# Graph-conv and layernorm kernel: split-float32r node projection, per-slot transpose buffers, and adjacency transposes started during the mix phase

A Trainium2 kernel in raw Bass, reviewed for correctness before it was run.

## The reference

~~~python
import numpy as np
import jax
import jax.numpy as jnp
def _softmax(x, axis=-1):
    return jax.nn.softmax(x, axis=axis)
def _gelu(x):
    return jax.nn.gelu(x, approximate=True)
def _silu(x):
    return jax.nn.silu(x)
def _sigmoid(x):
    return jax.nn.sigmoid(x)
def _layernorm(x, axis=-1, eps=1e-05):
    m = jnp.mean(x, axis=axis, keepdims=True)
    v = jnp.var(x, axis=axis, keepdims=True)
    return (x - m) / jnp.sqrt(v + eps)
def _scatter_add(tgt, idx, src, axis=0):
    return tgt.at[idx].add(src)
def _segment_sum(src, seg, n):
    return jax.ops.segment_sum(src, seg, n)
kernel_name = 'mk_adj_resnorm_d1_adj_r2_32e0d1'
def setup_inputs(seed: int=0):
    np.random.seed(seed)
    _w = jnp.asarray
    def _rec_inputs():
        import jax
        import jax.numpy as jnp
        _gk = jax.random.key(seed)
        x = -8.776e-05 + 1 * jax.random.normal(jax.random.fold_in(_gk, 1), (8192, 128), jnp.float32)
        _a = jax.random.bernoulli(jax.random.fold_in(_gk, 2), 0.000244141, (8192, 8192))
        _a = jnp.logical_or(_a, jnp.eye(8192, dtype=bool))
        _af = _a.astype(jnp.float32)
        _af = _af * jax.random.uniform(jax.random.fold_in(_gk, 3), (8192, 8192), jnp.float32, 0.05, 1)
        adj = _af
        return (x, adj)
    x, adj = _rec_inputs()
    def _L0_gnn_setup():
        import jax, jax.numpy as jnp
        import numpy as np
        N = 10000
        D = 128
        F = 128
        K = F // 8
        key = jax.random.key(seed)
        k1, k2, k3, k4, k5 = jax.random.split(key, 5)
        h = jax.random.normal(k1, (N, D), dtype=jnp.float32)
        adj = jax.random.uniform(k2, (N, N), dtype=jnp.float32)
        W1 = jax.random.normal(k3, (D, K), dtype=jnp.float32) * 0.05
        W2 = jax.random.normal(k4, (K, D, F), dtype=jnp.float32) * 0.05
        b = jax.random.normal(k5, (K, F), dtype=jnp.float32) * 0.05
        return {'h': h, 'adj': adj, 'W1': W1, 'W2': W2, 'b': b}
    _L0_gnn_all = _L0_gnn_setup()
    _L0_gnn_in = {k: v for k, v in _L0_gnn_all.items() if k in ('W1', 'W2', 'b')}
    del _L0_gnn_all
    return {'x': x, 'adj': adj, 'L0_gnn_W1': _L0_gnn_in['W1'], 'L0_gnn_W2': _L0_gnn_in['W2'], 'L0_gnn_b': _L0_gnn_in['b']}
def reference(x, adj, L0_gnn_W1, L0_gnn_W2, L0_gnn_b):
    import jax
    import jax.numpy as jnp
    def _L0_gnn_ref(h, adj, W1, W2, b):
        import jax, jax.numpy as jnp
        import numpy as np
        N = 10000
        D = 128
        F = 128
        K = F // 8
        node = h @ W1
        hw = jnp.einsum('nc,kcf->nkf', h, W2)
        x = jnp.einsum('nk,nkf->nf', node, hw)
        x = adj @ x
        x = x + node @ b
        return jax.nn.relu(x)
    x = _layernorm(x + _L0_gnn_ref(x, adj, L0_gnn_W1, L0_gnn_W2, L0_gnn_b), axis=-1)
    return x
_drawn_inputs = setup_inputs
def setup_inputs(seed=0):
    import zlib
    import numpy as np
    out = dict(_drawn_inputs(seed))
    spreads = {}
    factors = {}
    for name, (base, spread) in spreads.items():
        noise = np.random.default_rng([zlib.crc32(name.encode()), seed]).standard_normal(out[name].shape)
        drawn = base * np.exp(spread * noise) if base else spread * noise
        out[name] = jnp.asarray(drawn.astype(out[name].dtype))
    for name, factor in factors.items():
        out[name] = (out[name] * factor).astype(out[name].dtype)
    return out
~~~

## The kernel before

This version passed the check below.

~~~python
from contextlib import ExitStack
import concourse.bass as bass
from concourse import mybir
F32 = mybir.dt.float32
F32R = mybir.dt.float32r
ALU = mybir.AluOpType
ACT = mybir.ActivationFunctionType
P = 128
SQ = 32
NG = P // SQ
ROWS = 512
RG = ROWS // SQ
QT = ROWS // P
COLS = 1024
GC = COLS // NG
TC = COLS // P
HT = TC // 2
SPLIT = 5
LOP = 4
NATIVE = TC - SPLIT
ARING = 4
TRING = 2
SRING = 8
EPS = 1e-05
def graph_norm_kernel(nc, x, adj, W1, W2, b, out):
    N, D = x.shape
    K, _, F = W2.shape
    CH = N // COLS
    NB = N // ROWS
    KB = 512 // F
    KG = K // KB
    ORDER = (0, 2, 1, 3)
    KA = K // 2
    KV = K - KA
    SUMS = 2
    FOLDS = 2
    assert D == P and F == P and N % COLS == 0 and NB % 2 == 0
    assert KG == len(ORDER) and KA == 8 and LOP == SPLIT - 1
    assert (SPLIT * CH) % SRING == 0 and CH % ARING == 0 and CH % TRING == 0
    adj_v = adj.rearrange("(n r i) (c g j) -> n c g i r j", r=RG, i=SQ, c=CH, g=NG)
    x_cols = x.rearrange("(c g t i) d -> c g i t d", g=NG, t=TC, i=SQ)
    x_rows = x.rearrange("(n q p) d -> n p q d", q=QT, p=P)
    out_rows = out.rearrange("(n q p) d -> n p q d", q=QT, p=P)
    node_dram = nc.dram_tensor("node_transposed", [K, N], F32).ap()
    node_store_v = node_dram.rearrange("k (c g h i) -> c h k g i", g=NG, h=2, i=HT * SQ)
    node_load_v = node_dram.rearrange("k (n i) -> n k i", i=ROWS)
    with ExitStack() as ctx:
        def sem(name):
            return ctx.enter_context(nc.semaphore(name))
        def sb(name, shape, dtype=F32, scope=ctx):
            return scope.enter_context(nc.sbuf_tensor(name, shape, dtype))
        a_ring = sb("a_ring", [P, ARING, RG, GC])
        mix_hi = sb("mix_hi", [P, CH, SPLIT, F], F32R)
        mix_lo = sb("mix_lo", [P, CH, SPLIT, F], F32R)
        mix_f32 = sb("mix_f32", [P, CH, NATIVE, F])
        b_sb = sb("b_sb", [K, F])
        ones = sb("ones", [P, P])
        ident = sb("ident", [P, P])
        eps_sb = sb("eps_sb", [P, 1])
        nodeT = sb("nodeT", [K, 2, NG, HT * SQ])
        node_blk = sb("node_blk", [K, 2, ROWS])
        x_blk = sb("x_blk", [P, 2, QT, D])
        relu_sb = sb("relu_sb", [P, ROWS])
        y_sb = sb("y_sb", [P, QT, F])
        o_sb = sb("o_sb", [P, QT, F])
        stats = sb("stats", [P, QT, 6])
        mv = sb("mv", [P, QT, 2])
        std = sb("std", [P, QT])
        rstd = sb("rstd", [P, QT])
        with ExitStack() as early:
            w2_sb = sb("w2_sb", [P, K, F], scope=early)
            w2_hi = sb("w2_hi", [P, K, F], F32R, early)
            w2_lo = sb("w2_lo", [P, K, F], F32R, early)
            w1_sb = sb("w1_sb", [P, K], scope=early)
            xc = sb("xc", [P, 2, HT, D], scope=early)
            xT = sb("xT", [P, 2, HT, P], scope=early)
            xT_hi = sb("xT_hi", [P, 2, HT, P], F32R, early)
            xT_lo = sb("xT_lo", [P, 2, HT, P], F32R, early)
            node = sb("node", [P, 2, HT, K], scope=early)
            scaled = sb("scaled", [P, 2, KA, F], scope=early)
            folded_sum = sb("folded_sum", [P, 2, 2, F], scope=early)
            part = sb("part", [P, 2, 2, F], scope=early)
            mix_raw = sb("mix_raw", [P, SPLIT, F], scope=early)
        t_ring = sb("t_ring", [P, TRING, TC, ROWS])
        hi_ring = sb("hi_ring", [P, SRING, ROWS], F32R)
        lo_ring = sb("lo_ring", [P, SRING, ROWS], F32R)
        bank = [ctx.enter_context(nc.psum_tensor(f"bank{i}", [P, 512], F32)) for i in range(7)]
        acc = bank[0:2]
        prod = bank[0:4]
        turned_x = bank[4]
        node_ps = bank[5]
        nodeT_ps = bank[6]
        turned_o = bank[6]
        w1_in = sem("w1_in")
        w2_in = sem("w2_in")
        ones_set = sem("ones_set")
        ident_set = sem("ident_set")
        w2_hi_done = sem("w2_hi_done")
        w2_lo_done = sem("w2_lo_done")
        x_in = [sem(f"x_in{h}") for h in range(2)]
        x_turned = sem("x_turned")
        xT_copied = sem("xT_copied")
        xT_hi_done = sem("xT_hi_done")
        xT_lo_done = sem("xT_lo_done")
        node_done = sem("node_done")
        nodeT_copied = sem("nodeT_copied")
        node_copied = sem("node_copied")
        node_stored = [sem(f"node_stored{h}") for h in range(2)]
        prod_done = sem("prod_done")
        scaled_done = sem("scaled_done")
        folded = sem("folded")
        added = sem("added")
        summed = sem("summed")
        mix_lo_done = sem("mix_lo_done")
        mix_hi_done = sem("mix_hi_done")
        a_in = [sem(f"a_in{s}") for s in range(ARING)]
        transposed = sem("transposed")
        hi_done = sem("hi_done")
        lo_pool = sem("lo_pool")
        lo_dve = sem("lo_dve")
        native_used = sem("native_used")
        split_used = sem("split_used")
        node_in = [sem(f"node_in{s}") for s in range(2)]
        xb_in = [sem(f"xb_in{s}") for s in range(2)]
        acc_done = sem("acc_done")
        relu_done = sem("relu_done")
        o_turned = sem("o_turned")
        y_done = sem("y_done")
        stats_done = sem("stats_done")
        mv_done = sem("mv_done")
        std_done = sem("std_done")
        rstd_done = sem("rstd_done")
        normed = sem("normed")
        out_stored = sem("out_stored")
        UPC = 2
        def load_adj(eng, blk, c, groups):
            s = c % ARING
            for g in groups:
                eng.dma_start(a_ring[SQ * g:SQ * (g + 1), s], adj_v[blk, c, g]).then_inc(a_in[s], 16)
        def load_x_chunk(eng, c):
            for h in range(2):
                for g in range(NG):
                    eng.dma_start(xc[SQ * g:SQ * (g + 1), h],
                                  x_cols[c, g, :, HT * h:HT * (h + 1), :]).then_inc(x_in[h], 16)
        def next_chunk(blk, c):
            return (blk, c + ARING) if c + ARING < CH else (blk + 1, c + ARING - CH)
        TILES = TC * CH
        block = ctx.enter_context(nc.Block())
        @block.sync
        def _(sp):
            load_x_chunk(sp, 0)
            sp.dma_start(w1_sb[:], W1).then_inc(w1_in, 16)
            sp.dma_start(w2_sb[:], W2.rearrange("k c f -> c k f")).then_inc(w2_in, 16)
            sp.dma_start(b_sb[:], b).then_inc(w2_in, 16)
            def store_node(c, h):
                sp.wait_ge(nodeT_copied, 2 * c + h + 1)
                sp.dma_start(node_store_v[c, h], nodeT[:, h]).then_inc(node_stored[h], 16)
            def turn_over(c):
                sp.wait_ge(x_turned, 2 * c)
                load_x_chunk(sp, c)
                for h in range(2):
                    store_node(c - 1, h)
            turn_over(1)
            for c in range(ARING):
                load_adj(sp, 0, c, (0, 1))
            with sp.Fori(2, CH) as c:
                turn_over(c)
            for h in range(2):
                store_node(CH - 1, h)
            for h in range(2):
                sp.wait_ge(node_stored[h], 16 * CH)
            def store_out(blk):
                sp.wait_ge(normed, blk + 1)
                sp.dma_start(out_rows[blk], o_sb[:]).then_inc(out_stored, 16)
            def step(blk, par, first, last):
                for c in range(CH):
                    if not (last and c + ARING >= CH):
                        sp.wait_ge(transposed, UPC * (CH * blk + c + 1))
                        load_adj(sp, *next_chunk(blk, c), (0, 1))
                    if c == 0:
                        if not first:
                            sp.wait_ge(acc_done, blk - 1)
                        sp.dma_start(node_blk[:, par], node_load_v[blk]).then_inc(node_in[par], 16)
                    if c == 3:
                        if not first:
                            sp.wait_ge(y_done, blk - 1)
                        sp.dma_start(x_blk[:, par], x_rows[blk]).then_inc(xb_in[par], 16)
                    if c == CH - 1 and not (first and par == 0):
                        store_out(blk - 1)
            for par in range(2):
                step(par, par, True, False)
            with sp.Fori(1, NB // 2 - 1) as pair:
                for par in range(2):
                    step(2 * pair + par, par, False, False)
            for par in range(2):
                step(NB - 2 + par, par, False, par == 1)
            store_out(NB - 1)
            sp.wait_ge(out_stored, 16 * NB)
        @block.gpsimd
        def _(pool):
            nc.gpsimd.memset(eps_sb[:], EPS)
            nc.gpsimd.memset(ones[:], 1.0).then_inc(ones_set, 1)
            pool.wait_ge(ones_set, 1)
            nc.gpsimd.affine_select(out=ident[:], in_=ones[:], compare_op=ALU.is_equal, fill=0.0, base=0,
                                    pattern=[[-1, P]], channel_multiplier=1).then_inc(ident_set, 1)
            def lo_of_x(c, h, first):
                u = 2 * c + h
                pool.wait_ge(xT_hi_done, u + 1)
                if not first:
                    pool.wait_ge(prod_done, KG * HT * (u - 1))
                nc.gpsimd.tensor_tensor(xT_lo[:, h], xT[:, h], xT_hi[:, h], ALU.subtract).then_inc(xT_lo_done, 1)
            def fold(c, t, first):
                tile = TC * c + t
                par = t % 2
                sc = scaled[:, par]
                pool.wait_ge(scaled_done, KA * (tile + 1))
                nc.gpsimd.tensor_tensor(sc[:, 0:4], sc[:, 0:4], sc[:, 4:8], ALU.add).then_inc(folded, 1)
                pool.wait_ge(folded, FOLDS * tile + 1)
                if not (first and t < 2):
                    pool.wait_ge(summed, SUMS * (tile - 1))
                nc.gpsimd.tensor_tensor(folded_sum[:, par], sc[:, 0:2], sc[:, 2:4], ALU.add).then_inc(folded, 1)
            def fold_chunk(c, first, last):
                for t in range(TC):
                    if t % HT == 1 and not (last and t > HT):
                        h = 1 - t // HT
                        lo_of_x(c + t // HT, h, first and h == 1)
                    fold(c, t, first)
                pool.wait_ge(mix_hi_done, c + 1)
                nc.gpsimd.tensor_tensor(mix_lo[:, c], mix_raw[:], mix_hi[:, c], ALU.subtract).then_inc(mix_lo_done, 1)
            lo_of_x(0, 0, True)
            fold_chunk(0, True, False)
            with pool.Fori(1, CH - 1) as c:
                fold_chunk(c, False, False)
            fold_chunk(CH - 1, False, True)
            pool.wait_ge(summed, SUMS * TILES)
            pool.wait_ge(mix_lo_done, CH)
            def step(blk):
                for c in range(CH):
                    for t in range(LOP):
                        u = CH * blk + c
                        i = SPLIT * u + t
                        s = (SPLIT * c + t) % SRING
                        pool.wait_ge(hi_done, i + 1)
                        if not (isinstance(i, int) and i < SRING):
                            pool.wait_ge(split_used, i - SRING + 1)
                        nc.gpsimd.tensor_tensor(lo_ring[:, s], t_ring[:, c % TRING, t], hi_ring[:, s],
                                                ALU.subtract).then_inc(lo_pool, 1)
            step(0)
            with pool.Fori(1, NB) as blk:
                step(blk)
        @block.scalar
        def _(act):
            def copy_x(c, h, first):
                u = 2 * c + h
                act.wait_ge(x_turned, u + 1)
                if not first:
                    act.wait_ge(prod_done, KG * HT * (u - 1))
                    act.wait_ge(xT_lo_done, u - 1)
                nc.scalar.copy(xT[:, h].rearrange("p t n -> p (t n)"), turned_x[:]).then_inc(xT_copied, 1)
            def hi_of_x(c, h):
                act.wait_ge(xT_copied, 2 * c + h + 1)
                nc.scalar.copy(xT_hi[:, h], xT[:, h]).then_inc(xT_hi_done, 1)
            def copy_node(c, h, first):
                u = 2 * c + h
                act.wait_ge(node_done, u + 1)
                if not first:
                    act.wait_ge(scaled_done, KA * HT * (u - 1))
                    act.wait_ge(added, KV * HT * (u - 1))
                nc.scalar.copy(node[:, h].rearrange("p t k -> p (t k)"),
                               node_ps[:, 0:HT * K]).then_inc(node_copied, 1)
            def copy_nodeT(c, h, first):
                act.wait_ge(node_done, 2 * c + h + 1)
                if not first:
                    act.wait_ge(node_stored[h], 16 * c)
                nc.scalar.copy(nodeT[:, h].rearrange("k g (t i) -> k t g i", t=HT),
                               nodeT_ps[0:K, :].rearrange("k (t g i) -> k t g i", t=HT, g=NG)
                               ).then_inc(nodeT_copied, 1)
            def hi_of_mix(c):
                act.wait_ge(summed, SUMS * (TC * c + SPLIT))
                nc.scalar.copy(mix_hi[:, c], mix_raw[:]).then_inc(mix_hi_done, 1)
            def scale_bank(c, t, q, first):
                tile = TC * c + t
                h, par = t // HT, t % 2
                if t % HT == 0:
                    act.wait_ge(node_copied, 2 * c + h + 1)
                if not (first and t < 2):
                    act.wait_ge(folded, FOLDS * (tile - 1))
                act.wait_ge(prod_done, KG * tile + ORDER.index(q) + 1)
                for k in range(KB * q, KB * (q + 1)):
                    nc.scalar.activation(scaled[:, par, k], prod[q][:, F * (k % KB):F * (k % KB + 1)],
                                         ACT.Copy, scale=node[:, h, t % HT, k:k + 1]).then_inc(scaled_done, 1)
            def scale_chunk(c, first, last):
                for t in range(TC):
                    scale_bank(c, t, 0, first)
                    h = 1 - t // HT
                    nxt = (c + t // HT, h)
                    more = not (last and h == 0)
                    other = first and h == 1
                    if more and t % HT == 1:
                        hi_of_x(*nxt)
                    if more and t % HT == 2:
                        copy_node(*nxt, other)
                    if t == TC - 1:
                        hi_of_mix(c)
                    scale_bank(c, t, 1, first)
                    if more and t % HT == 0:
                        copy_x(*nxt, other)
                    if more and t % HT == 2:
                        copy_nodeT(*nxt, other)
            copy_x(0, 0, True)
            hi_of_x(0, 0)
            act.wait_ge(w2_in, 32)
            for q in ORDER:
                nc.scalar.copy(w2_hi[:, KB * q:KB * (q + 1)], w2_sb[:, KB * q:KB * (q + 1)]).then_inc(w2_hi_done, 1)
            copy_node(0, 0, True)
            copy_nodeT(0, 0, True)
            scale_chunk(0, True, False)
            for c in range(ARING):
                load_adj(act, 0, c, (2, 3))
            with act.Fori(1, CH - 1) as c:
                scale_chunk(c, False, False)
            scale_chunk(CH - 1, False, True)
            act.wait_ge(summed, SUMS * TILES)
            act.wait_ge(mix_lo_done, CH)
            def relu(blk, par):
                act.wait_ge(acc_done, blk + 1)
                act.wait_ge(o_turned, blk)
                nc.scalar.activation(relu_sb[:], acc[par][:], ACT.Relu).then_inc(relu_done, 1)
            def deviation(blk):
                act.wait_ge(mv_done, QT * (blk + 1))
                act.wait_ge(rstd_done, blk)
                nc.scalar.activation(std[:], mv[:, :, 1], ACT.Sqrt, bias=eps_sb[:]).then_inc(std_done, 1)
            def step(blk, par, first, last):
                for c in range(CH):
                    u = CH * blk + c
                    act.wait_ge(transposed, UPC * (u + 1))
                    if not (last and c + ARING >= CH):
                        load_adj(act, *next_chunk(blk, c), (2, 3))
                    for t in range(SPLIT):
                        i = SPLIT * u + t
                        s = (SPLIT * c + t) % SRING
                        if not (isinstance(i, int) and i < SRING):
                            act.wait_ge(split_used, i - SRING + 1)
                        nc.scalar.copy(hi_ring[:, s], t_ring[:, c % TRING, t]).then_inc(hi_done, 1)
                    if c == 1 and not (first and par == 0):
                        relu(blk - 1, 1 - par)
                    if c == 4 and not (first and par == 0):
                        deviation(blk - 1)
            for par in range(2):
                step(par, par, True, False)
            with act.Fori(1, NB // 2 - 1) as pair:
                for par in range(2):
                    step(2 * pair + par, par, False, False)
            for par in range(2):
                step(NB - 2 + par, par, False, par == 1)
            relu(NB - 1, 1)
            deviation(NB - 1)
        @block.vector
        def _(dve):
            def combine(c, t, first):
                tile = TC * c + t
                h, par = t // HT, t % 2
                if not (first and t < 2):
                    dve.wait_ge(summed, SUMS * (tile - 1))
                for n in range(KV):
                    k = KA + n
                    if k % KB == 0:
                        dve.wait_ge(prod_done, KG * tile + ORDER.index(k // KB) + 1)
                    if not (first and t == 0 and n < 2):
                        dve.wait_ge(added, KV * tile + n - 1)
                    src = prod[k // KB][:, F * (k % KB):F * (k % KB + 1)]
                    factor = node[:, h, t % HT, k:k + 1]
                    dst = part[:, par, n % 2]
                    if n < 2:
                        ins = nc.vector.tensor_scalar(dst, src, factor, None, ALU.mult)
                    else:
                        ins = nc.vector.scalar_tensor_tensor(out=dst, in0=src, scalar=factor, in1=dst,
                                                             op0=ALU.mult, op1=ALU.add)
                    ins.then_inc(added, 1)
                    if not (first and t == 0):
                        last_c, last_t = (c, t - 1) if t else (c - 1, TC - 1)
                        if n == KB-1:
                            join(last_c, last_t)
                        if n == KB+1:
                            complete(last_c, last_t)
            def join(c, t):
                tile = TC * c + t
                dve.wait_ge(added, KV * (tile + 1))
                dve.wait_ge(folded, FOLDS * (tile + 1))
                nc.vector.tensor_tensor(part[:, t % 2], part[:, t % 2], folded_sum[:, t % 2],
                                        ALU.add).then_inc(summed, 1)
            def complete(c, t):
                dve.wait_ge(summed, SUMS * (TC * c + t) + 1)
                dst = mix_raw[:, t] if t < SPLIT else mix_f32[:, c, t - SPLIT]
                nc.vector.tensor_tensor(dst, part[:, t % 2, 0], part[:, t % 2, 1], ALU.add).then_inc(summed, 1)
            def combine_chunk(c, first):
                for t in range(TC):
                    if t % HT == 0:
                        dve.wait_ge(node_copied, 2 * c + t // HT + 1)
                    if t == 1 and not first:
                        dve.wait_ge(mix_lo_done, c)
                    combine(c, t, first)
            for n, q in enumerate(ORDER):
                dve.wait_ge(w2_hi_done, n + 1)
                w = slice(KB * q, KB * (q + 1))
                nc.vector.tensor_tensor(w2_lo[:, w], w2_sb[:, w], w2_hi[:, w], ALU.subtract).then_inc(w2_lo_done, 1)
            combine_chunk(0, True)
            with dve.Fori(1, CH) as c:
                combine_chunk(c, False)
            join(CH - 1, TC - 1)
            complete(CH - 1, TC - 1)
            dve.wait_ge(summed, SUMS * TILES)
            dve.wait_ge(mix_lo_done, CH)
            def transpose(u, c, h):
                if not (isinstance(u, int) and u < TRING):
                    if h == 1:
                        dve.wait_ge(hi_done, SPLIT * (u - TRING + 1))
                        dve.wait_ge(lo_pool, LOP * (u - TRING + 1))
                        dve.wait_ge(lo_dve, u - TRING + 1)
                    else:
                        dve.wait_ge(native_used, u - TRING + 1)
                tiles = slice(SPLIT, TC) if h == 0 else slice(0, SPLIT)
                src = a_ring[:, c % ARING].rearrange("p r (t i) -> p t r i", i=SQ)[:, tiles]
                nc.vector.transpose(t_ring[:, c % TRING, tiles].rearrange("p t (r i) -> p t r i", i=SQ), src
                                    ).then_inc(transposed, 1)
            def lo_part(u, c):
                i = SPLIT * u + LOP
                s = (SPLIT * c + LOP) % SRING
                dve.wait_ge(hi_done, i + 1)
                if not (isinstance(i, int) and i < SRING):
                    dve.wait_ge(split_used, i - SRING + 1)
                nc.vector.tensor_tensor(lo_ring[:, s], t_ring[:, c % TRING, LOP], hi_ring[:, s],
                                        ALU.subtract).then_inc(lo_dve, 1)
            def finish(pair, par, stage):
                blk = 2 * pair + par
                if stage == 0:
                    dve.wait_ge(o_turned, blk + 1)
                    dve.wait_ge(xb_in[par], 16 * (pair + 1))
                    nc.vector.tensor_tensor(y_sb[:].rearrange("p q f -> p (q f)"), turned_o[:],
                                            x_blk[:, par].rearrange("p q f -> p (q f)"), ALU.add
                                            ).then_inc(y_done, 1)
                if stage == 1:
                    dve.wait_ge(y_done, blk + 1)
                    for q in range(QT):
                        nc.vector.bn_stats(stats[:, q], y_sb[:, q]).then_inc(stats_done, 1)
                if stage == 2:
                    for q in range(QT):
                        nc.vector.bn_aggr(mv[:, q], stats[:, q]).then_inc(mv_done, 1)
                if stage == 3:
                    dve.wait_ge(std_done, blk + 1)
                    nc.vector.reciprocal(rstd[:], std[:]).then_inc(rstd_done, 1)
                if stage == 4:
                    dve.wait_ge(rstd_done, blk + 1)
                    dve.wait_ge(out_stored, 16 * blk)
                    for q in range(QT):
                        ins = nc.vector.tensor_scalar(o_sb[:, q], y_sb[:, q], mv[:, q, 0:1],
                                                      rstd[:, q:q + 1], ALU.subtract, ALU.mult)
                    ins.then_inc(normed, 1)
            def before_variances(blk):
                dve.wait_ge(stats_done, QT * (blk + 1))
                dve.wait_ge(std_done, blk)
            STAGE_AT = {8: 0, 9: 1, 10: 2, 12: 3, 14: 4}
            def step(pair, par, first):
                blk = 2 * pair + par
                for c in range(CH):
                    u = CH * blk + c
                    dve.wait_ge(a_in[c % ARING], 16 * NG * (CH // ARING * blk + c // ARING + 1))
                    for h in range(2):
                        stage = STAGE_AT.get(UPC * c + h)
                        if stage == 2 and not first:
                            before_variances(blk - 1)
                        transpose(u, c, h)
                        if stage is not None and not first:
                            finish(pair - 1 + par, 1 - par, stage)
                    if not (first and c == 0):
                        lo_part(u - 1, (c - 1) % CH)
            for par in range(2):
                step(0, par, par == 0)
            with dve.Fori(1, NB // 2) as pair:
                for par in range(2):
                    step(pair, par, False)
            lo_part(NB * CH - 1, CH - 1)
            for stage in range(5):
                if stage == 2:
                    before_variances(NB - 1)
                finish(NB // 2 - 1, 1, stage)
        @block.tensor
        def _(pe):
            def turn_x(c, h):
                u = 2 * c + h
                pe.wait_ge(x_in[h], 16 * NG * (c + 1))
                pe.wait_ge(xT_copied, u)
                for t in range(HT):
                    ins = nc.tensor.transpose(turned_x[:, P * t:P * (t + 1)], xc[:, h, t], ident[:])
                ins.then_inc(x_turned, 1)
            def make_node(c, h):
                u = 2 * c + h
                pe.wait_ge(xT_copied, u + 1)
                pe.wait_ge(node_copied, u)
                pe.wait_ge(nodeT_copied, u)
                nc.tensor.matmul(nodeT_ps[0:K, :], w1_sb[:], xT[:, h].rearrange("p t n -> p (t n)"),
                                 start=True, stop=True)
                for t in range(HT):
                    ins = nc.tensor.matmul(node_ps[:, K * t:K * (t + 1)], xT[:, h, t], w1_sb[:],
                                           start=True, stop=True)
                ins.then_inc(node_done, 1)
            def products(c, t, first):
                h = t // HT
                if t % HT == 0:
                    pe.wait_ge(xT_hi_done, 2 * c + h + 1)
                    pe.wait_ge(xT_lo_done, 2 * c + h + 1)
                hi, lo = xT_hi[:, h, t % HT], xT_lo[:, h, t % HT]
                for n, q in enumerate(ORDER):
                    if first and t == 0:
                        pe.wait_ge(w2_lo_done, n + 1)
                    elif q < KG // 2:
                        pe.wait_ge(scaled_done, KA * (TC * c + t - 1) + KB * (q + 1))
                    else:
                        pe.wait_ge(added, KV * (TC * c + t - 1) + KB * (q - KG // 2 + 1))
                    w = slice(KB * q, KB * (q + 1))
                    w_hi = w2_hi[:, w].rearrange("p k f -> p (k f)")
                    w_lo = w2_lo[:, w].rearrange("p k f -> p (k f)")
                    nc.tensor.matmul(prod[q][:], lo, w_hi, start=True, stop=False)
                    nc.tensor.matmul(prod[q][:], hi, w_lo, start=False, stop=False)
                    nc.tensor.matmul(prod[q][:], hi, w_hi, start=False, stop=True).then_inc(prod_done, 1)
            def mix_chunk(c, first, last):
                for t in range(TC):
                    products(c, t, first)
                    h = 1 - t // HT
                    if not (last and h == 0):
                        if t % HT == 0:
                            turn_x(c + t // HT, h)
                        if t % HT == 1:
                            make_node(c + t // HT, h)
            pe.wait_ge(ident_set, 1)
            turn_x(0, 0)
            pe.wait_ge(w1_in, 16)
            make_node(0, 0)
            mix_chunk(0, True, False)
            with pe.Fori(1, CH - 1) as c:
                mix_chunk(c, False, False)
            mix_chunk(CH - 1, False, True)
            pe.wait_ge(summed, SUMS * TILES)
            pe.wait_ge(mix_lo_done, CH)
            def turn_result(blk):
                pe.wait_ge(relu_done, blk + 1)
                pe.wait_ge(y_done, blk)
                for q in range(QT):
                    ins = nc.tensor.transpose(turned_o[:, P * q:P * (q + 1)], relu_sb[:, P * q:P * (q + 1)],
                                              ident[:])
                ins.then_inc(o_turned, 1)
            def step(pair, par, first):
                blk = 2 * pair + par
                if not first:
                    pe.wait_ge(relu_done, blk - 1)
                sums = acc[par][:]
                for c in range(CH):
                    u = CH * blk + c
                    pe.wait_ge(transposed, UPC * u + 1)
                    for t in range(SPLIT, TC):
                        ins = nc.tensor.matmul(sums, mix_f32[:, c, t - SPLIT], t_ring[:, c % TRING, t],
                                               start=(c == 0 and t == SPLIT), stop=False)
                    ins.then_inc(native_used, 1)
                    for t in range(SPLIT):
                        s = (SPLIT * c + t) % SRING
                        pe.wait_ge(hi_done, SPLIT * u + t + 1)
                        if t < LOP:
                            pe.wait_ge(lo_pool, LOP * u + t + 1)
                        else:
                            pe.wait_ge(lo_dve, u + 1)
                        nc.tensor.matmul(sums, mix_lo[:, c, t], hi_ring[:, s], start=False, stop=False)
                        nc.tensor.matmul(sums, mix_hi[:, c, t], lo_ring[:, s], start=False, stop=False)
                        nc.tensor.matmul(sums, mix_hi[:, c, t], hi_ring[:, s], start=False, stop=False
                                         ).then_inc(split_used, 1)
                    if c == 1 and not (first and par == 0):
                        turn_result(blk - 1)
                pe.wait_ge(node_in[par], 16 * (pair + 1))
                nc.tensor.matmul(sums, b_sb[:], node_blk[:, par], start=False, stop=True
                                 ).then_inc(acc_done, 1)
            for par in range(2):
                step(0, par, True)
            with pe.Fori(1, NB // 2) as pair:
                for par in range(2):
                    step(pair, par, False)
            turn_result(NB - 1)
def kernel(x, adj, L0_gnn_W1, L0_gnn_W2, L0_gnn_b):
    import numpy as np
    import concourse.bacc as bacc
    from concourse.bass_utils import run_bass_kernel_spmd
    nc = bacc.Bacc("TRN2", target_bir_lowering=False, num_devices=1)
    arrays = {"x": x, "adj": adj, "W1": L0_gnn_W1, "W2": L0_gnn_W2, "b": L0_gnn_b}
    arrays = {name: np.ascontiguousarray(a) for name, a in arrays.items()}
    ins = [nc.dram_tensor(name, a.shape, mybir.dt.from_np(a.dtype), kind="ExternalInput").ap()
           for name, a in arrays.items()]
    out = nc.dram_tensor("out", x.shape, F32, kind="ExternalOutput").ap()
    graph_norm_kernel(nc, *ins, out)
    return run_bass_kernel_spmd(nc, [arrays], core_ids=[0]).results[0]["out"]
~~~

## The change

The node projection `x @ W1` into `node_ps` moves from native fp32 to the three-product float32r split that the W2 products already use. It adds `w1_hi` and `w1_lo` and reuses `xT_hi` and `xT_lo`. The transpose ring becomes one tensor per slot, and slot 0 is placed last in SBUF. With that placement the Vector engine can transpose the first adjacency chunk during the last mix chunk, so the main phase starts with its first input ready.

~~~diff
--- before.py
+++ after.py
@@ -71,8 +71,10 @@
             w2_sb = sb("w2_sb", [P, K, F], scope=early)
             w2_hi = sb("w2_hi", [P, K, F], F32R, early)
             w2_lo = sb("w2_lo", [P, K, F], F32R, early)
             w1_sb = sb("w1_sb", [P, K], scope=early)
+            w1_hi = sb("w1_hi", [P, K], F32R, early)
+            w1_lo = sb("w1_lo", [P, K], F32R, early)
             xc = sb("xc", [P, 2, HT, D], scope=early)
             xT = sb("xT", [P, 2, HT, P], scope=early)
             xT_hi = sb("xT_hi", [P, 2, HT, P], F32R, early)
             xT_lo = sb("xT_lo", [P, 2, HT, P], F32R, early)
@@ -80,11 +82,11 @@
             scaled = sb("scaled", [P, 2, KA, F], scope=early)
             folded_sum = sb("folded_sum", [P, 2, 2, F], scope=early)
             part = sb("part", [P, 2, 2, F], scope=early)
             mix_raw = sb("mix_raw", [P, SPLIT, F], scope=early)
-        t_ring = sb("t_ring", [P, TRING, TC, ROWS])
         hi_ring = sb("hi_ring", [P, SRING, ROWS], F32R)
         lo_ring = sb("lo_ring", [P, SRING, ROWS], F32R)
+        t_ring = [sb(f"t_ring{s}", [P, TC, ROWS]) for s in reversed(range(TRING))][::-1]
         bank = [ctx.enter_context(nc.psum_tensor(f"bank{i}", [P, 512], F32)) for i in range(7)]
         acc = bank[0:2]
         prod = bank[0:4]
         turned_x = bank[4]
@@ -94,8 +96,10 @@
         w1_in = sem("w1_in")
         w2_in = sem("w2_in")
         ones_set = sem("ones_set")
         ident_set = sem("ident_set")
+        w1_hi_done = sem("w1_hi_done")
+        w1_lo_done = sem("w1_lo_done")
         w2_hi_done = sem("w2_hi_done")
         w2_lo_done = sem("w2_lo_done")
         x_in = [sem(f"x_in{h}") for h in range(2)]
         x_turned = sem("x_turned")
@@ -226,8 +230,10 @@
                         lo_of_x(c + t // HT, h, first and h == 1)
                     fold(c, t, first)
                 pool.wait_ge(mix_hi_done, c + 1)
                 nc.gpsimd.tensor_tensor(mix_lo[:, c], mix_raw[:], mix_hi[:, c], ALU.subtract).then_inc(mix_lo_done, 1)
+            pool.wait_ge(w1_hi_done, 1)
+            nc.gpsimd.tensor_tensor(w1_lo[:], w1_sb[:], w1_hi[:], ALU.subtract).then_inc(w1_lo_done, 1)
             lo_of_x(0, 0, True)
             fold_chunk(0, True, False)
             with pool.Fori(1, CH - 1) as c:
                 fold_chunk(c, False, False)
@@ -242,9 +248,9 @@
                         s = (SPLIT * c + t) % SRING
                         pool.wait_ge(hi_done, i + 1)
                         if not (isinstance(i, int) and i < SRING):
                             pool.wait_ge(split_used, i - SRING + 1)
-                        nc.gpsimd.tensor_tensor(lo_ring[:, s], t_ring[:, c % TRING, t], hi_ring[:, s],
+                        nc.gpsimd.tensor_tensor(lo_ring[:, s], t_ring[c % TRING][:, t], hi_ring[:, s],
                                                 ALU.subtract).then_inc(lo_pool, 1)
             step(0)
             with pool.Fori(1, NB) as blk:
                 step(blk)
@@ -306,8 +312,10 @@
                     if more and t % HT == 0:
                         copy_x(*nxt, other)
                     if more and t % HT == 2:
                         copy_nodeT(*nxt, other)
+            act.wait_ge(w1_in, 16)
+            nc.scalar.copy(w1_hi[:], w1_sb[:]).then_inc(w1_hi_done, 1)
             copy_x(0, 0, True)
             hi_of_x(0, 0)
             act.wait_ge(w2_in, 32)
             for q in ORDER:
@@ -340,9 +348,9 @@
                         i = SPLIT * u + t
                         s = (SPLIT * c + t) % SRING
                         if not (isinstance(i, int) and i < SRING):
                             act.wait_ge(split_used, i - SRING + 1)
-                        nc.scalar.copy(hi_ring[:, s], t_ring[:, c % TRING, t]).then_inc(hi_done, 1)
+                        nc.scalar.copy(hi_ring[:, s], t_ring[c % TRING][:, t]).then_inc(hi_done, 1)
                     if c == 1 and not (first and par == 0):
                         relu(blk - 1, 1 - par)
                     if c == 4 and not (first and par == 0):
                         deviation(blk - 1)
@@ -356,8 +364,20 @@
             relu(NB - 1, 1)
             deviation(NB - 1)
         @block.vector
         def _(dve):
+            def transpose(u, c, h):
+                if not (isinstance(u, int) and u < TRING):
+                    if h == 1:
+                        dve.wait_ge(hi_done, SPLIT * (u - TRING + 1))
+                        dve.wait_ge(lo_pool, LOP * (u - TRING + 1))
+                        dve.wait_ge(lo_dve, u - TRING + 1)
+                    else:
+                        dve.wait_ge(native_used, u - TRING + 1)
+                tiles = slice(SPLIT, TC) if h == 0 else slice(0, SPLIT)
+                src = a_ring[:, c % ARING].rearrange("p r (t i) -> p t r i", i=SQ)[:, tiles]
+                nc.vector.transpose(t_ring[c % TRING][:, tiles].rearrange("p t (r i) -> p t r i", i=SQ), src
+                                    ).then_inc(transposed, 1)
             def combine(c, t, first):
                 tile = TC * c + t
                 h, par = t // HT, t % 2
                 if not (first and t < 2):
@@ -378,11 +398,11 @@
                                                              op0=ALU.mult, op1=ALU.add)
                     ins.then_inc(added, 1)
                     if not (first and t == 0):
                         last_c, last_t = (c, t - 1) if t else (c - 1, TC - 1)
-                        if n == KB-1:
+                        if n == KB - 1:
                             join(last_c, last_t)
-                        if n == KB+1:
+                        if n == KB + 1:
                             complete(last_c, last_t)
             def join(c, t):
                 tile = TC * c + t
                 dve.wait_ge(added, KV * (tile + 1))
@@ -392,45 +412,38 @@
             def complete(c, t):
                 dve.wait_ge(summed, SUMS * (TC * c + t) + 1)
                 dst = mix_raw[:, t] if t < SPLIT else mix_f32[:, c, t - SPLIT]
                 nc.vector.tensor_tensor(dst, part[:, t % 2, 0], part[:, t % 2, 1], ALU.add).then_inc(summed, 1)
-            def combine_chunk(c, first):
+            def combine_chunk(c, first, last):
                 for t in range(TC):
                     if t % HT == 0:
                         dve.wait_ge(node_copied, 2 * c + t // HT + 1)
                     if t == 1 and not first:
                         dve.wait_ge(mix_lo_done, c)
                     combine(c, t, first)
+                    if last and t in (2, 5):
+                        if t == 2:
+                            dve.wait_ge(a_in[0], 16 * NG)
+                        transpose(0, 0, t // 3)
             for n, q in enumerate(ORDER):
                 dve.wait_ge(w2_hi_done, n + 1)
                 w = slice(KB * q, KB * (q + 1))
                 nc.vector.tensor_tensor(w2_lo[:, w], w2_sb[:, w], w2_hi[:, w], ALU.subtract).then_inc(w2_lo_done, 1)
-            combine_chunk(0, True)
-            with dve.Fori(1, CH) as c:
-                combine_chunk(c, False)
+            combine_chunk(0, True, False)
+            with dve.Fori(1, CH - 1) as c:
+                combine_chunk(c, False, False)
+            combine_chunk(CH - 1, False, True)
             join(CH - 1, TC - 1)
             complete(CH - 1, TC - 1)
             dve.wait_ge(summed, SUMS * TILES)
             dve.wait_ge(mix_lo_done, CH)
-            def transpose(u, c, h):
-                if not (isinstance(u, int) and u < TRING):
-                    if h == 1:
-                        dve.wait_ge(hi_done, SPLIT * (u - TRING + 1))
-                        dve.wait_ge(lo_pool, LOP * (u - TRING + 1))
-                        dve.wait_ge(lo_dve, u - TRING + 1)
-                    else:
-                        dve.wait_ge(native_used, u - TRING + 1)
-                tiles = slice(SPLIT, TC) if h == 0 else slice(0, SPLIT)
-                src = a_ring[:, c % ARING].rearrange("p r (t i) -> p t r i", i=SQ)[:, tiles]
-                nc.vector.transpose(t_ring[:, c % TRING, tiles].rearrange("p t (r i) -> p t r i", i=SQ), src
-                                    ).then_inc(transposed, 1)
             def lo_part(u, c):
                 i = SPLIT * u + LOP
                 s = (SPLIT * c + LOP) % SRING
                 dve.wait_ge(hi_done, i + 1)
                 if not (isinstance(i, int) and i < SRING):
                     dve.wait_ge(split_used, i - SRING + 1)
-                nc.vector.tensor_tensor(lo_ring[:, s], t_ring[:, c % TRING, LOP], hi_ring[:, s],
+                nc.vector.tensor_tensor(lo_ring[:, s], t_ring[c % TRING][:, LOP], hi_ring[:, s],
                                         ALU.subtract).then_inc(lo_dve, 1)
             def finish(pair, par, stage):
                 blk = 2 * pair + par
                 if stage == 0:
@@ -463,14 +476,16 @@
             def step(pair, par, first):
                 blk = 2 * pair + par
                 for c in range(CH):
                     u = CH * blk + c
+                    early = first and c == 0
                     dve.wait_ge(a_in[c % ARING], 16 * NG * (CH // ARING * blk + c // ARING + 1))
                     for h in range(2):
                         stage = STAGE_AT.get(UPC * c + h)
                         if stage == 2 and not first:
                             before_variances(blk - 1)
-                        transpose(u, c, h)
+                        if not early:
+                            transpose(u, c, h)
                         if stage is not None and not first:
                             finish(pair - 1 + par, 1 - par, stage)
                     if not (first and c == 0):
                         lo_part(u - 1, (c - 1) % CH)
@@ -495,21 +510,21 @@
                 ins.then_inc(x_turned, 1)
             def make_node(c, h):
                 u = 2 * c + h
                 pe.wait_ge(xT_copied, u + 1)
+                pe.wait_ge(xT_lo_done, u + 1)
                 pe.wait_ge(node_copied, u)
                 pe.wait_ge(nodeT_copied, u)
                 nc.tensor.matmul(nodeT_ps[0:K, :], w1_sb[:], xT[:, h].rearrange("p t n -> p (t n)"),
                                  start=True, stop=True)
                 for t in range(HT):
-                    ins = nc.tensor.matmul(node_ps[:, K * t:K * (t + 1)], xT[:, h, t], w1_sb[:],
-                                           start=True, stop=True)
+                    dst = node_ps[:, K * t:K * (t + 1)]
+                    nc.tensor.matmul(dst, xT_lo[:, h, t], w1_hi[:], start=True, stop=False)
+                    nc.tensor.matmul(dst, xT_hi[:, h, t], w1_lo[:], start=False, stop=False)
+                    ins = nc.tensor.matmul(dst, xT_hi[:, h, t], w1_hi[:], start=False, stop=True)
                 ins.then_inc(node_done, 1)
             def products(c, t, first):
                 h = t // HT
-                if t % HT == 0:
-                    pe.wait_ge(xT_hi_done, 2 * c + h + 1)
-                    pe.wait_ge(xT_lo_done, 2 * c + h + 1)
                 hi, lo = xT_hi[:, h, t % HT], xT_lo[:, h, t % HT]
                 for n, q in enumerate(ORDER):
                     if first and t == 0:
                         pe.wait_ge(w2_lo_done, n + 1)
@@ -533,9 +548,9 @@
                         if t % HT == 1:
                             make_node(c + t // HT, h)
             pe.wait_ge(ident_set, 1)
             turn_x(0, 0)
-            pe.wait_ge(w1_in, 16)
+            pe.wait_ge(w1_lo_done, 1)
             make_node(0, 0)
             mix_chunk(0, True, False)
             with pe.Fori(1, CH - 1) as c:
                 mix_chunk(c, False, False)
@@ -557,9 +572,9 @@
                 for c in range(CH):
                     u = CH * blk + c
                     pe.wait_ge(transposed, UPC * u + 1)
                     for t in range(SPLIT, TC):
-                        ins = nc.tensor.matmul(sums, mix_f32[:, c, t - SPLIT], t_ring[:, c % TRING, t],
+                        ins = nc.tensor.matmul(sums, mix_f32[:, c, t - SPLIT], t_ring[c % TRING][:, t],
                                                start=(c == 0 and t == SPLIT), stop=False)
                     ins.then_inc(native_used, 1)
                     for t in range(SPLIT):
                         s = (SPLIT * c + t) % SRING
~~~

## The check

The check is the build for the chip, then a run in the instruction-level simulator with its race detector on. The run must end, and the outputs must be finite and agree with the reference within bounds. The ways it can end:

A. it passes
B. a data race: two accesses to the same memory (SBUF, PSUM or DRAM) that nothing orders, a PSUM bank conflict among them
C. a semaphore race: a wait that different increments can meet, or an increment or clear that is not ordered with a wait and can change what the wait sees
D. deadlock or hang: instructions wait on each other for ever, whether the build finds the cycle, the simulator stops, or the run times out
E. NaN or inf turns up in an output or on the way
F. wrong values: finite, but they differ from the reference by more than the check allows
G. a read of memory that was never written or still holds another tile's data, or an access out of bounds
H. the build refuses the kernel: no space, an operand or instruction that the hardware rules do not allow, or a check of the builder such as low-precision accumulation
I. the chip stops the program with an error

## The review, before the run

**Least trusted: the early `transpose(0, 0, 1)` and where `t_ring[0]` lies.** The `early` scope closes before `hi_ring`, `lo_ring` and the `t_ring` slots are allocated, so both sets start at the same SBUF offset. Offsets below are bytes per partition from that base.

Early set:
- `w2_sb`, `w2_hi`, `w2_lo`: 0–24576.
- `w1_sb`, `w1_hi`, `w1_lo`: up to 24768.
- `xc`, `xT`, `xT_hi`, `xT_lo`: up to 41152.
- `node`: up to 41664.
- `scaled`: 41664–49856.
- `folded_sum`: 49856–51904.
- `part`: 51904–53952.
- `mix_raw`: 53952–56512.

Late set:
- `hi_ring`: 0–16384.
- `lo_ring`: 16384–32768.
- `t_ring1`: 32768–49152.
- `t_ring0`: 49152–65536, with 2048 bytes per tile.

Padding of small tensors can only push the end of the early set further up.

`combine_chunk(CH - 1, False, True)` calls `transpose(0, 0, t // 3)` at t = 2 and t = 5.
- h = 0 writes tiles 5–7, which is 59392–65536. That lies above 56512 and is safe.
- h = 1 writes tiles 0–4, which is 49152–59392. That covers the end of `scaled[:, 1]` (k = 6 and 7), and all of `folded_sum`, `part` and `mix_raw`.

All four are live after t = 5 of the last chunk.
- `part[:, 1]` for tile 5 is not joined until `join(last_c, last_t)` inside `combine(c, 6)`.
- ACT reads `mix_raw` in `hi_of_mix(c)` at t = 7, and Pool reads it afterwards for `mix_lo`.
- Pool writes `folded_sum` for tiles 5, 6 and 7.
- ACT writes `scaled[:, 1, 6:8]` for tiles 5 and 7.

Nothing orders several of these accesses against the transpose.
- Pool's fold of tile 6 waits for `summed` ≥ `SUMS * (tile - 1)`. DVE reaches that value in `complete` of tile 4, before it issues the transpose.
- ACT's `hi_of_mix` waits for `SUMS * (TC * c + SPLIT)`, which is the same increment.
- For u = 0 the transpose skips every ring wait, and the one wait added for it is on `a_in[0]`.
- The protecting waits, `dve.wait_ge(summed, SUMS * TILES)` and `mix_lo_done`, come after `combine_chunk`. Before the change they preceded every transpose.
- On DVE itself, the last `scalar_tensor_tensor` into `part` is also not waited for before the transpose overwrites it.

These are unordered write/write and read/write pairs on the same bytes. The mix and the first adjacency tiles would be corrupted.

**Checked and safe:**
- `a_in[0]`: four DMAs of 16 give 64, which matches `16 * NG`. SP and ACT issue the loads well before the last chunk.
- `transposed`: the early calls give 2, and `if not early` skips exactly those two. Later thresholds `UPC * u + 1` and `UPC * (u + 1)` still hold. Refilling `a_ring` slot 0 waits for 2.
- `w1` chain: the DMA leads to ACT (`w1_in`), then Pool (`w1_hi_done`), then PE (`w1_lo_done`). `w1_sb` is covered transitively.
- `products` lost its `xT_hi_done` and `xT_lo_done` waits. `make_node` for the same half runs earlier on PE and waits `xT_lo_done` ≥ u+1, and Pool raises that only after seeing `xT_hi_done`.
- Reuse of `xT_hi` and `xT_lo`: `prod_done` ≥ `KG * HT * (u - 1)` comes after `make_node(u-2)` in PE order.
- No cycle from the new `make_node` wait: Pool's `lo_of_x` at `t % HT == 1` needs ACT's `hi_of_x`, which sits after `scale_bank(c, t, 0)`. That needs only products already issued and folds that Pool issues before its `lo_of_x`.
- `node_ps`: the four groups run one after another, each with its own `start`. A later start clears bits but not finished data, as the PSUM page of the Trainium skill states.
- `hi_ring`, `lo_ring` and `t_ring1` over early buffers: every writer first waits for all of `summed` and `mix_lo_done`.
- Space: about 138.9 KB plus 65.5 KB, the same peak as before.
- Numerics of the three-term split match those of the W2 path.

Chances: A 4, B 85, C 1, D 1, E 1, F 6, G 1, H 1, I 0.

Forecast: B

## The result

The version failed with a data race.

~~~text
RaceCondition: Single-core race (core 0)
WRITE(t_ring0) without proper synchronization with prior op READ(part) which is DVE instruction #621, but this WRITE is only synchronized with DVE instructions through #620.
Prior Instruction I-3537 : DVE TensorTensor wait:S[summed]>=121 out=[dt.float32@mix_raw_set+512:[[640, 128], [1, 128]]] in=[dt.float32@part_set:[[512, 128], [1, 128]], dt.float32@part_set+128:[[512, 128], [1, 128]]] op=AluOpType.add  update:S[summed]++1
Current Instruction I-3542 : DVE StreamTranspose out=[dt.float32@t_ring0_set:[[4096, 128], [1, 2560]]] in=[dt.float32@a_ring_set:[[16384, 128], [32, 5], [256, 16], [1, 32]]]  update:S[transposed]++1
~~~

## The repair

A later version passed the same check. Against the failing version:

~~~diff
--- before.py
+++ after.py
@@ -68,7 +68,6 @@
         std = sb("std", [P, QT])
         rstd = sb("rstd", [P, QT])
         with ExitStack() as early:
-            w2_sb = sb("w2_sb", [P, K, F], scope=early)
             w2_hi = sb("w2_hi", [P, K, F], F32R, early)
             w2_lo = sb("w2_lo", [P, K, F], F32R, early)
             w1_sb = sb("w1_sb", [P, K], scope=early)
@@ -80,6 +79,7 @@
             xT_lo = sb("xT_lo", [P, 2, HT, P], F32R, early)
             node = sb("node", [P, 2, HT, K], scope=early)
             scaled = sb("scaled", [P, 2, KA, F], scope=early)
+            w2_sb = scaled[:].rearrange("p s k f -> p (s k) f")
             folded_sum = sb("folded_sum", [P, 2, 2, F], scope=early)
             part = sb("part", [P, 2, 2, F], scope=early)
             mix_raw = sb("mix_raw", [P, SPLIT, F], scope=early)
@@ -154,7 +154,7 @@
         def _(sp):
             load_x_chunk(sp, 0)
             sp.dma_start(w1_sb[:], W1).then_inc(w1_in, 16)
-            sp.dma_start(w2_sb[:], W2.rearrange("k c f -> c k f")).then_inc(w2_in, 16)
+            sp.dma_start(w2_sb, W2.rearrange("k c f -> c k f")).then_inc(w2_in, 16)
             sp.dma_start(b_sb[:], b).then_inc(w2_in, 16)
             def store_node(c, h):
                 sp.wait_ge(nodeT_copied, 2 * c + h + 1)
@@ -289,6 +289,8 @@
                 h, par = t // HT, t % 2
                 if t % HT == 0:
                     act.wait_ge(node_copied, 2 * c + h + 1)
+                if first and t == 0:
+                    act.wait_ge(w2_lo_done, KG)
                 if not (first and t < 2):
                     act.wait_ge(folded, FOLDS * (tile - 1))
                 act.wait_ge(prod_done, KG * tile + ORDER.index(q) + 1)
~~~

## Which parts matter

Each of these was run through the same check:

- only the part of the repair at lines 83 to 83 (from `folded_sum = sb("folded_sum", [P, 2, 2, F], scope=early)`) of the failing version: failed with a data race ("RaceCondition: Single-core race (core 0) / WRITE(t_ring0) without proper synchronization with prior op READ(scaled) which is Pool instruction #155, but this WRITE is only synchronized with Pool instructions through #154. / Prior Instruction I-791 :  PL TensorTensor wait:S[scaled_done]>=496 out=[dt.float32@scaled_set+1024:[[2048, 128], [1, 512]]] in=[dt.float32@scaled_set+1024:[[2048, 128], [1, 512]], dt.float32@scaled_set+1536:[[2048, 128], [1, 512]]] op=AluOpType.add  update:S[folded]++1")
- only the part of the repair at lines 292 to 292 (from `if not (first and t < 2):`) of the failing version: failed with a data race, as before
- the repair without its part at lines 71 to 71 (from `w2_sb = sb("w2_sb", [P, K, F], scope=early)`) of the failing version: failed with a data race ("RaceCondition: Single-core race (core 0) / WRITE(t_ring0) without proper synchronization with prior op READ(scaled) which is Pool instruction #155, but this WRITE is only synchronized with Pool instructions through #154. / Prior Instruction I-791 :  PL TensorTensor wait:S[scaled_done]>=496 out=[dt.float32@scaled_set+1024:[[2048, 128], [1, 512]]] in=[dt.float32@scaled_set+1024:[[2048, 128], [1, 512]], dt.float32@scaled_set+1536:[[2048, 128], [1, 512]]] op=AluOpType.add  update:S[folded]++1")
- the repair without its part at lines 157 to 157 (from `sp.dma_start(w2_sb[:], W2.rearrange("k c f -> c k f")).then_inc(w2_in,`) of the failing version: passed the check
- the repair without its part at lines 292 to 292 (from `if not (first and t < 2):`) of the failing version: passed the check

## Why

**Fault.** The change issues transposes into `t_ring[0]` before the mix phase ends, while that slot still shares bytes with buffers of the closed `early` scope. The lines are `transpose(0, 0, t // 3)` in `combine_chunk`, and the `t_ring` list allocated after that scope.

Take bytes per partition from the base the two sets share, computed from the shapes with K = 16:
- Early set: `scaled` 41664–49856, `folded_sum` to 51904, `part` to 53952, `mix_raw` to 56512.
- Later set: `t_ring0` starts at 49152, 2048 bytes per tile.

The call at t = 2 has h = 0 and writes tiles 5–7, from 59392 up, clear of everything early. The call at t = 5 has h = 1 and writes tiles 0–4, 49152–59392. It covers `mix_raw`, `part`, `folded_sum` and the last 704 bytes of `scaled`.

**The message.** The current instruction writes 2560 elements, which is five tiles of 512, so it is the h = 1 call. The prior one waits `S[summed]>=121`. By `SUMS * (TC * c + t) + 1` that is tile 60, c = 7, t = 4: `complete(7, 4)`, issued inside `combine(7, 5)` at `n == KB + 1`.

After it DVE issues n = 6 and n = 7, then the transpose. The n = 7 step waits `added` ≥ `KV * tile + n - 1` = 8·61 + 6 = 494, which proves n = 5 finished. That is the instruction just before `complete`, so DVE is known through #620 and `complete` is #621. For u = 0 `transpose` adds no wait of its own. The waits that used to precede every transpose, on `SUMS * TILES` and on `mix_lo_done`, now come later.

**Not only a same-engine pair.** With the layout unchanged, two partial runs name Pool instead. `S[scaled_done]>=496` is `KA * (tile + 1)` for tile 61, the first add of `fold` at c = 7, t = 5. It reads `scaled[:, 1, 4:8]`, whose end lies under `t_ring0`. DVE first waits for that fold in `join` during t = 6.

**What cures it.** The cure is line 71 with line 83. Dropping the separate `w2_sb` frees 8192 bytes, and the alias onto `scaled` gives W2 a new place. The early set now ends at 56512 − 8192 = 48320, below 49152, so `t_ring0` shares no bytes with it. The missing order is not added; it is no longer needed. The overlap itself is gone, so this is a real cure.

The runs agree. The repair without line 71 still races, and line 83 alone still races, because the layout is the same. Line 71 alone was not run; it would leave `w2_sb` undefined.

**What does not matter.**
- Line 157 only drops `[:]`; the repair passes without it.
- Line 292, the `w2_lo_done` wait, is also not needed; the repair passes without it and it cures nothing alone. Order already exists. `scaled[:, 0, 0:4]` is written after `prod_done` ≥ 1, which PE raises after `w2_lo_done` ≥ 1. `scaled[:, 0, 4:8]` is written after `prod_done` ≥ 3, behind `w2_lo_done` ≥ 3. For t = 1 every part is done.
- Lines 71 and 83 without both others: not run.

The W1 split and the removed waits in `products` stay in the passing version, so they are not the fault.

**Not settled.** Each run prints one finding, so the overlaps with `folded_sum` and `mix_raw` rest on the arithmetic. No printed text gives the addresses. Why those two partial runs name `scaled` before `part` is not shown. Moving the h = 1 call behind the `summed` and `mix_lo_done` waits should also work by the code: not run.

## On a chip

Harm is likely: by the code, DVE itself writes `part` for tiles 6 and 7 over `t_ring0` after the transpose, ACT's `hi_of_mix` and Pool's `mix_lo` read `mix_raw` with nothing holding the transpose back from overwriting it, and ACT may write `scaled` over fresh `t_ring0` data, giving finite wrong sums. The Trainium skill's "Trainium Architecture — The Big Picture" says engines run in parallel and calls unsynchronised access to the same memory a real hazard. The printed DVE pair is one engine reading and then writing, and nothing shown says whether that pair alone would go wrong; no chip run is shown.

## The review in hindsight

The review forecast B and was right. The deciding step was computing the offsets of both allocation sets and splitting the two early calls: "h = 1 writes tiles 0–4, which is 49152–59392", against live buffers up to 56512. It then noted that "For u = 0 the transpose skips every ring wait", and that the protecting waits now come after `combine_chunk`.

It did not list the exact pair the tool printed, the read of `part[:, 0]` by `complete` for tile 4 inside the same `combine`. It named `part[:, 1]` of tile 5 and the unwaited last `scalar_tensor_tensor` instead. The buffer, the call and the reason are the same. Its entry for the end of `scaled[:, 1]` matches the bytes in the Pool race of the partial runs, though it listed ACT's writes there and not Pool's read.

## What to carry to other kernels

When an instruction is moved ahead of a phase boundary, list which buffers of the old phase share its bytes, and check them against every wait it used to stand behind. Compute the offsets of both scopes with real sizes, and do it per sub-range: here tiles 5–7 were clear and tiles 0–4 were not. Check later writes to those bytes as well as earlier reads: a wait in front of the moved instruction does not help if the old phase still writes there afterwards, as `part` is written here for tiles 6 and 7. The repair here changed the layout: shrinking the early set by 8192 bytes removed the overlap, and the extra wait in the repair was not needed.
